# A change to a kernel

A Trainium2 kernel in raw Bass. Each change is traced through the code before it is run; then its result is given, and at the end why.

## The kernel

This version passes the check below. Parts that the changes do not touch are left out, as marked.

~~~python
from contextlib import ExitStack
import numpy as np
import concourse.bass as bass
from concourse import mybir
F32 = mybir.dt.float32
BF16 = mybir.dt.bfloat16
I32 = mybir.dt.int32
U32 = mybir.dt.uint32
ALU = mybir.AluOpType
ACT_FN = mybir.ActivationFunctionType
AX_X = mybir.AxisListType.X
P = 128
BATCH, SEQ, DIM = 4, 1024, 128
TOKENS = BATCH * SEQ
TILES = TOKENS // P
TPB = SEQ // P
BANK = 512
TPG = BANK // P
GROUPS = TILES // TPG
HEADS, HD = 16, 8
VW = HD + 1
EXPERTS, TOPK, HIDDEN = 8, 2, 256
LN_EPS, RMS_EPS = 1e-5, 1e-6
HALVES = 2
SIZES, FIRST = (20, 12, 16, 8, 8), (0, 20, 0, 16, 24)
ROUNDS = len(SIZES)
MOST = max(SIZES)
R_SIZE, R_FIRST, ROUND_OF = (20, 8, 4, 16, 8, 8), (0, 20, 28, 0, 16, 24), (0, 1, 1, 2, 3, 4)
R_AT = (0, 0, 8, 0, 0, 8)
STREAMED, OPENS, CLOSES = (1,), (1,), (0, 2, 3, 4, 5)
OTHER_ROWS = {3: (0,), 4: (0, 1), 5: (1, 2)}
REGION = SIZES[1] * P + P
BY_EXP = (3,)
UNIT = 2
SLOT_TILES = [size * TOPK + EXPERTS - 1 for size in SIZES]
MOST_SLOTS = max(SLOT_TILES)
UNITS = [(tiles + UNIT - 1) // UNIT for tiles in SLOT_TILES]
# ... lines 38 to 44 left out
HALF_OF, OFFSETS_OF = (0, 1, 0, 1, 1), (0, 1, 0, 1, 2)
BASE_TILE = (0, 0, 0, 0, SLOT_TILES[3])
HALF_SLOTS = [max(base + tiles for base, tiles, of in zip(BASE_TILE, SLOT_TILES, HALF_OF) if of == half) for half in range(HALVES)]
NG, NB, AHEAD, RING = 4, 2, 3, 8
EXPERT_COLS = 2 * HIDDEN + HIDDEN // P * DIM
# ... lines 50 to 56 left out
QK_ROWS = len(Q_PARTS) * HD
MAX_ROWS = 2
MAX_SCORE = 60.0
ROUND_UP, SHARE = 1.01, 1 / 32
STACK = 64
NEIGHBOUR = [(lane // HD ^ 1) * HD + lane % HD for lane in range(32)]
PAIRS = HEADS // 2
HPG = 4
# ... lines 65 to 72 left out
FIRST_MIXES, FIRST_AT = 4, {2: 0, 3: 48}
DVE_MIXES = 2
SIDE_MIXES = 2 * GROUPS - FIRST_MIXES
# ... lines 76 to 95 left out
        self.count, self.use, self.after, self.count_at = [0] * 8, {}, {}, {}
# ... lines 97 to 101 left out
        self.after[stage] = list(self.count)
# ... lines 103 to 163 left out
def turn_of(works, count=2):
# ... lines 165 to 192 left out
    first, second = list(first), list(second)
    out = first[:lag]
    first = first[lag:]
    while first or second:
        out += first[:1] + second[:1]
        first, second = first[1:], second[1:]
    return out
def route_part(r, first, last):
    yield OTHER, ("rroot", r, first * TPG, last * TPG)
    for at in range(first, last, 2):
        some = range(at, min(at + 2, last))
# ... lines 204 to 220 left out
    for piece in pieces:
# ... lines 222 to 248 left out
    for piece in k.start:
        if piece[0] in MIX_BANKS:
# ... lines 251 to 278 left out
        for piece in out:
# ... lines 280 to 322 left out
    for piece in [p for out in k.a_plan for p in out]:
# ... lines 324 to 333 left out
    if piece[0] in MIX_BANKS:
        return (piece[0], 1, piece[1])
    if piece[0] in ("xt", "norms", "bound", "max", "div", "turn", "proj"):
        return piece
    if piece[0] in ("lxt", "lz", "lv", "lkt", "lstate", "ldiv", "lturn", "lproj", "rext", "rscore", "rcount"):
        return piece
    return None
def plan_linear(k):
# ... lines 342 to 362 left out
        for piece in pieces:
# ... lines 364 to 367 left out
    for n in range(len(L_STEPS) + L_LAG):
        before, state, sums = [], None, None
# ... lines 370 to 406 left out
        if ("rplace", 3) in extra:
            scatters = transfers("scat", 3)
        fill(extra)
        k.l_plan.append((before, state, out, extra))
# ... lines 411 to 436 stand in the diff
    slots = [[] for _ in range(2 * (len(seq) + 3))]
# ... lines 438 to 449 stand in the diff
        for g in range(SIZES[r] // TPG):
            slots[(26 if r == one else begin[r] + 5) + 4 * g].append(("keep", r, g))
    back = 0
    for r in rounds[:-1]:
        back = max(back, begin[r + 1] + 6)
        for n, piece in enumerate(transfers("gath", r)[:LOOP_TILES[r] * TOPK]):
            slots[back + n].append(piece)
        for at in range(LOOP_TILES[r]):
            n = min(back + TOPK * at + 5, len(slots) - 1)
            slots[n].append(("cadd", r, at))
            if at % TPG == TPG - 1:
                slots[min(n + 1, len(slots) - 1)].append(("cstat" if one == 0 else "out", r, at // TPG))
                if one == 0:
                    slots[n + 2].append(("lfac", 0, at // TPG, 1))
                if one == 0 and at < 2 * TPG:
                    slots[n + 3].append(("lnorm", at // TPG))
        back += TOPK * LOOP_TILES[r]
# ... lines 467 to 473 stand in the diff
    plan = [(slots[2 * i], slots[2 * i + 1]) for i in range(len(seq) + 3)]
    k.e_plan[rounds] = plan
    for i, (first, second) in enumerate(plan):
        if i < len(seq):
            k.banks.fill(("egt",) + seq[i], 0)
        for piece in first:
# ... lines 480 to 485 left out
        for piece in second:
# ... lines 487 to 512 left out
def dve_norm_factors(V, k, tiles=slice(0, TILES)):
    dve_need(V, k, k.moments_done)
    V.tensor_scalar(k.var[:, tiles], k.moments[:, tiles, 1], LN_EPS, None, ALU.add).then_inc(k.root_in, 1)
    for some in root_parts(tiles):
# ... lines 517 to 522 left out
def pool_inverse_roots(G, k, parts):
    k.roots_given += 1
    G.wait_ge(k.root_in, k.roots_given)
    for out, var in parts:
        G.tensor_tensor(out, var, k.minus_half[:, 0:1].broadcast_to(var.shape), ALU.pow).then_inc(k.root_out, 1)
def pool_norm_factors(G, k, tiles):
    pool_inverse_roots(G, k, [(k.rstd[:, some], k.var[:, some]) for some in root_parts(tiles)])
def dve_normalise(V, k, g, out, ready):
    V.wait_ge(k.root_out, max(k.root_of[t] for t in range(g * TPG, (g + 1) * TPG)))
# ... lines 532 to 543 left out
def sp_load(S, k, t):
    tiles = t["x"].rearrange("(n p) c -> p n c", p=P)
# ... lines 546 to 551 left out
    for name in LATE_CONSTANTS:
        S.dma_start(k.const[name][:], t[name]).then_inc(k.late_in, 16)
def act_load(A, k, t):
    for name in MIX_CONSTANTS:
        A.dma_start(k.const[name][:], t[name]).then_inc(k.mix_in, 16)
    for name in ATTENTION_CONSTANTS:
        A.dma_start(k.const[name][:], t[name]).then_inc(k.attn_in, 16)
# ... lines 559 to 572 left out
    kind, g = piece[0], piece[1] if len(piece) > 1 else None
    if kind not in MIX_BANKS:
# ... lines 575 to 607 left out
def dve_mix(V, k, piece):
    d = k.mix
    kind, g = piece[0], piece[1] if len(piece) > 1 else None
# ... lines 611 to 626 left out
    elif kind == "shift":
        some = slice(DVE_MIXES * TPG, FIRST_MIXES * TPG)
        V.wait_ge(k.root_out, max(k.root_of[t] for t in range(some.start, some.stop)))
# ... lines 630 to 649 left out
    kind, g = piece[0], piece[1] if len(piece) > 1 else None
# ... lines 651 to 693 left out
    def side(piece):
        kind, j = piece[0], piece[1] if len(piece) > 1 else None
        if kind not in MIX_BANKS:
            return
        key = (kind, 1, j)
        bank, n = k.use[key]
        if kind == "mt":
            T.wait_ge(k.mix_xn, DVE_MIXES + j + 1)
            pe_turn_group(T, k, key, lambda i: side_areas(k, j)[0][:, i, :])
            return
        if n:
            T.wait_ge(k.free[bank], n)
        if kind == "mk":
            T.wait_ge(k.mix_inputs, j + 1)
            pe_product(T, k.ps[:, bank, :], w[:, 1, :], d.mixed_k, strips).then_inc(k.full[bank], 1)
        elif kind == "mr":
            T.wait_ge(k.mix_inputs, j + 1)
            for i in range(TPG):
                instruction = pe_product(T, k.ps[:, bank, i * P:(i + 1) * P], d.mixed_r[:, i * P:(i + 1) * P], w[:, 0, :], strips)
            instruction.then_inc(k.full[bank], 1)
        elif kind == "mv":
            T.wait_ge(k.mix_act, FIRST_MIXES + j + 1)
            for i in range(TPG):
                instruction = pe_product(T, k.ps[:, bank, i * P:(i + 1) * P], side_areas(k, j)[1][:, i * P:(i + 1) * P], w[:, 2, :],
                                         strips)
            instruction.then_inc(k.full[bank], 1)
# ... lines 720 to 722 left out
    def side(piece):
        kind, j = piece[0], piece[1] if len(piece) > 1 else None
        if kind == "x_stats":
            dve_mix(V, k, piece)
        elif kind == "mixed":
            dve_mix(V, k, ("ms", j))
        elif kind in ("factors", "x_factors"):
            dve_norm_factors(V, k, slice(piece[1], piece[2]))
        if kind not in ("mn", "mt", "mx", "mk", "mv", "ms"):
            return
        at = (j % 2) * BANK
        xt = d.xt[:, j // 2 % 2, :]
        bank, n = k.use.get((kind, 1, j), (None, None))
        if kind == "mn":
            dve_normalise(V, k, side_group(j), side_areas(k, j)[0], k.mix_xn)
        elif kind == "mt":
            V.wait_ge(k.full[bank], n + 1)
            V.tensor_copy(xt[:, 1 + at:1 + at + BANK], k.ps[:, bank, :]).then_inc(k.free[bank], 1)
        elif kind == "mx":
            V.wait_ge(k.mix_diff, j + 1)
            if j:
                r_bank, r_n = k.use["mr", 1, j - 1]
                V.wait_ge(k.full[r_bank], r_n + 1)
            V.scalar_tensor_tensor(d.mixed_k, d.difference, mus[:, 1:2], xt[:, at:at + BANK], ALU.mult, ALU.add)
            V.scalar_tensor_tensor(d.mixed_r[:, :], d.difference, mus[:, 0:1], xt[:, at:at + BANK], ALU.mult,
                                   ALU.add).then_inc(k.mix_inputs, 1)
        elif kind == "mk":
            V.wait_ge(k.full[bank], n + 1)
            V.tensor_scalar(side_areas(k, j)[1], k.ps[:, bank, :], 0.0, 0.5, ALU.max, ALU.mult).then_inc(k.free[bank], 1)
        elif kind == "mv":
            V.wait_ge(k.full[bank], n + 1)
            V.scalar_tensor_tensor(side_areas(k, j)[3], side_areas(k, j)[2], 1.0, k.ps[:, bank, :], ALU.add,
                                   ALU.mult).then_inc(k.free[bank], 1)
        elif kind == "ms":
            V.wait_ge(k.mix_added, FIRST_MIXES + j + 1)
            dve_statistics(V, k, side_group(j))
# ... lines 759 to 761 left out
    def side(piece):
        if piece[0] == "mr":
            j = piece[1]
            bank, n = k.use["mr", 1, j]
            A.wait_ge(k.full[bank], n + 1)
            A.activation(side_areas(k, j)[2], k.ps[:, bank, :], ACT_FN.Tanh, scale=0.5).then_inc(k.free[bank], 1)
# ... lines 768 to 770 left out
    def side(piece):
        kind, j = piece[0], piece[1] if len(piece) > 1 else None
        if kind in ("factors", "x_factors"):
            pool_norm_factors(G, k, slice(piece[1], piece[2]))
        elif kind == "md":
            at = (j % 2) * BANK
            xt = d.xt[:, j // 2 % 2, :]
            bank, n = k.use["mt", 1, j]
            G.wait_ge(k.free[bank], n + 1)
            G.tensor_tensor(d.difference, xt[:, 1 + at:1 + at + BANK], xt[:, at:at + BANK],
                            ALU.subtract).then_inc(k.mix_diff, 1)
        elif kind == "mk":
            bank, n = k.use["mk", 1, j]
            G.wait_ge(k.free[bank], n + 1)
            act = side_areas(k, j)[1]
            G.tensor_tensor(act, act, act, ALU.mult).then_inc(k.mix_act, 1)
        elif kind == "mv":
            bank, n = k.use["mv", 1, j]
            G.wait_ge(k.free[bank], n + 1)
            g = side_group(j)
            xg = k.x[:, g * TPG:(g + 1) * TPG, :].rearrange("p t c -> p (t c)")
            G.tensor_tensor(xg, xg, side_areas(k, j)[3], ALU.add).then_inc(k.mix_added, 1)
    return side
def pe_attention_side(T, k, strips=1):
    d, w = k.attn, k.const["qk_w"]
    def side(piece):
        kind, b = piece[0], piece[1] if len(piece) > 1 else None
# ... lines 798 to 800 left out
        elif kind == "rot" and piece[:4] in k.use:
            _, _, i, which, part = piece
# ... lines 803 to 821 left out
        elif kind == "val":
            _, _, half, part = piece
# ... lines 824 to 873 left out
    side = pe_attention_side(T, k)
    for piece in k.start:
# ... lines 876 to 879 left out
def pe_attention(T, k):
    d = k.attn
    side = pe_attention_side(T, k, HPG)
    T.wait_ge(k.a_filled, 1)
    T.wait_ge(k.a_blank, 16 * 4)
    def scores(n, b, half, group, kt):
# ... lines 886 to 893 left out
        for e in range(2):
# ... lines 895 to 898 left out
            for s in range(2):
                rows = slice(s * STACK, s * STACK + QK_ROWS + MAX_ROWS)
# ... lines 901 to 925 left out
        for piece in k.a_plan[n]:
# ... lines 927 to 934 left out
def pe_true_maxima(T, k, b):
# ... lines 936 to 938 left out
    with T.Fori(0, PAIRS):
        with T.Fori(0, TPB):
            T.wait_ge(k.true_laid, 1)
            T.sem_clear(k.true_laid)
            for s in range(2):
                rows = slice(s * STACK, s * STACK + QK_ROWS)
# ... lines 945 to 951 left out
def dve_true_maxima(V, k, b):
# ... lines 953 to 958 left out
    with V.Fori(0, PAIRS) as pair:
        with V.Fori(0, TPB) as qt:
            for s in range(2):
                rows = slice(s * STACK, s * STACK + QK_ROWS)
# ... lines 963 to 981 left out
def dve_attention_side(V, k):
    d, bias = k.attn, k.const["attn_b"]
    def side(piece):
        kind, b = piece[0], piece[1] if len(piece) > 1 else None
# ... lines 986 to 1029 left out
        elif kind == "cut" and piece[2] < 2:
            i, part = piece[1:]
# ... lines 1032 to 1083 left out
def dve_bound(V, k, b, bank, n):
    d, qk_head = k.attn, k.const["qk_head"]
    last, last_n = k.use["norms", b, 2 * HALVES - 1]
    V.wait_ge(k.free[last], last_n + 1)
# ... lines 1088 to 1112 left out
    side = dve_attention_side(V, k)
    for piece in k.start:
# ... lines 1115 to 1123 left out
    side = dve_attention_side(V, k)
# ... lines 1125 to 1129 left out
        for piece in k.a_plan[n]:
# ... lines 1131 to 1138 left out
def act_start(A, k):
    d = k.attn
    for piece in k.start:
# ... lines 1142 to 1149 left out
        if piece[0] == "cut":
            i, part = piece[1:]
# ... lines 1152 to 1160 left out
            else:
                A.wait_ge(k.a_less[s], 2 * (i // 2) + part)
# ... lines 1163 to 1185 left out
        for piece in k.a_plan[n]:
# ... lines 1187 to 1196 left out
    def side(piece):
        kind, b = piece[0], piece[1] if len(piece) > 1 else None
        if kind == "rot" and piece[3] == piece[4] == 1:
            i = piece[2]
            if b:
                G.wait_ge(k.a_turned, 4 * (b - 1) + i + 1)
            else:
                bank, n = k.use[piece[:4]]
                G.wait_ge(k.free[bank], n + 1)
            if 4 * b + i >= 2:
                G.wait_ge(k.a_parts, 4 * b + i - 1)
            G.tensor_tensor(d.roped[:, i % 2, :], *rotated(d, b, i), ALU.add).then_inc(k.a_roped, 1)
        elif kind == "proj":
            g = HALVES * b + piece[2]
            bank, n = k.use[piece]
            G.wait_ge(k.free[bank], n + 1)
            xg = k.x[:, g * TPG:(g + 1) * TPG, :]
            bias = k.const["attn_rows"][:, 1, :][:, None, :].broadcast_to([P, TPG, DIM])
            G.tensor_tensor(xg, xg, bias, ALU.add).then_inc(k.a_added, 1)
    return side
def pool_start(G, k):
    side = pool_attention_side(G, k)
    for piece in k.start:
# ... lines 1220 to 1222 left out
    side = pool_attention_side(G, k)
# ... lines 1224 to 1227 left out
        for piece in pieces:
# ... lines 1229 to 1246 left out
def sp_attention(S, k, expert_w):
# ... lines 1248 to 1259 left out
    def stack_parts(b, qk, pairs, done):
        for row, slot in enumerate(ROW_SLOTS[qk]):
            for s in range(2):
                source = k.dram["parts"][b % 2, qk, s, slot:slot + 2].rearrange("k (d r) t -> (k d) (r t)", r=PAIRS)
                rows = slice(s * STACK + 16 * row, s * STACK + 16 * (row + 1))
# ... lines 1265 to 1298 left out
    for slots in k.dram["slots"]:
        zero = k.zeros[:, 0:DIM][:, None, :].broadcast_to([P, slots.shape[0] // P, DIM])
        S.dma_start(slots.rearrange("(n p) c -> p n c", p=P), zero).then_inc(k.slots_zero, 16)
# ... lines 1302 to 1307 left out
    def side(piece):
        kind, r = piece[0], piece[1] if len(piece) > 1 else 0
        if kind == "rext":
            g = piece[2]
            T.wait_ge(k.e_xr, R_TILES_BEFORE[r] // TPG + g + 1)
            pe_turn_group(T, k, piece, lambda i: d.xr[:, R_FIRST[r] + g * TPG + i, :])
        elif kind == "rscore":
            g = piece[2]
            x_bank, x_n = k.use["rext", r, g]
            T.wait_ge(k.free[x_bank], x_n + 1)
            if (r, g) == (0, 0):
                T.wait_ge(k.router_ready, 1)
            bank, n = k.use[piece]
            if n:
                T.wait_ge(k.free[bank], n)
            for i in range(TPG):
                instruction = T.matmul(k.ps[:, bank, i * EXPERTS:(i + 1) * EXPERTS], d.xrt[:, g % 2, i * P:(i + 1) * P],
                                       k.router[:, :], start=True, stop=True)
            instruction.then_inc(k.full[bank], 1)
        elif kind == "rcount":
            bank, n = k.use[piece]
            T.wait_ge(k.e_both, r + 1)
            if n:
                T.wait_ge(k.free[bank], n)
            routes = R_SIZE[r] * EXPERTS
            flat = d.both[:, R_AT[r]:R_AT[r] + R_SIZE[r], :].rearrange("p t e -> p (t e)")
            T.matmul(k.ps[:, bank, 0:routes], k.before[:, :], flat, start=True, stop=True)
            T.matmul(k.ps[:, bank, routes:2 * routes], k.ones_bf[:, :], flat, start=True,
                     stop=True).then_inc(k.full[bank], 1)
    return side
def dve_route(V, k):
# ... lines 1339 to 1341 left out
    def then(instruction):
        dve_then(V, k, instruction)
    def side(piece):
        kind, r = piece[0], piece[1] if len(piece) > 1 else 0
        q = r % len(R_SIZE)
        size, own = R_SIZE[q], slice(R_AT[q], R_AT[q] + R_SIZE[q])
# ... lines 1348 to 1352 left out
        if kind == "rroot":
            some = slice(R_AT[r] + piece[2], R_AT[r] + piece[3])
# ... lines 1355 to 1361 left out
            for at in range(piece[2], piece[3], 2 * TPG):
                k.roots_due += 1
                k.route_root[r, at // TPG] = k.roots_due
# ... lines 1365 to 1371 stand in the diff
                t = R_FIRST[r] + at
                instruction = V.tensor_scalar(d.xr[:, t, :], k.x[:, t, :], k.moments[:, t, 0:1],
                                              d.root[:, 1, R_AT[r] + at:R_AT[r] + at + 1], ALU.subtract, ALU.mult)
# ... lines 1375 to 1381 left out
        elif kind == "rtop":
            c = piece[2]
            source = (score, scored2)[c]
            rev = k.const["rev_expert"][:, None, :].broadcast_to([P, size, EXPERTS])
            if c == 0:
                for due, near, tiles in k.keep_due:
                    V.wait_ge(k.root_out, due)
# ... lines 1389 to 1391 left out
                k.keep_due = []
                last, last_n = k.use["rscore", r, size // TPG - 1]
                V.wait_ge(k.free[last], last_n + 1)
# ... lines 1395 to 1400 stand in the diff
                then(V.scalar_tensor_tensor(scored2, hot[0], -3.0e38, score, ALU.mult, ALU.add))
            else:
                V.tensor_tensor(both, hot[0], hot[1], ALU.add).then_inc(k.e_both, 1)
                V.tensor_tensor(gap, top[:, 1, :], top[:, 0, :], ALU.subtract).then_inc(k.e_gap, 1)
        elif kind == "rcount":
# ... lines 1406 to 1408 left out
            V.tensor_copy(place.rearrange("p t e -> p (t e)"), k.ps[:, bank, 0:routes]).then_inc(k.free[bank], 1)
            then(V.tensor_tensor_scan(running.rearrange("p e t -> p (e t)"), total.rearrange("p e t -> p (e t)"),
                                      k.zeros[:, 0:routes], 0.0, ALU.add, ALU.add))
# ... lines 1412 to 1418 stand in the diff
                                         ALU.mult, ALU.add))
                V.tensor_tensor(d.count[:, :], running[:, :, size - 1], base[:, :, 0], ALU.subtract)
                then(V.tensor_tensor(d.first[:, :], d.stop[:, :], base[:, :, 0], ALU.subtract))
                V.tensor_tensor(d.stop[:, :], d.stop[:, :], d.count[:, :], ALU.add)
            else:
                then(V.tensor_tensor(d.count[:, :], running[:, :, size - 1], base[:, :, 0], ALU.subtract))
                then(V.tensor_scalar(d.count_i[:, :], d.count[:, :], float(P - 1), None, ALU.add))
                then(V.tensor_scalar(d.count_i[:, :], d.count_i[:, :], 7, None, ALU.arith_shift_right))
                then(V.tensor_copy(d.tiles[:, :], d.count_i[:, :]))
                then(V.tensor_tensor_scan(d.ends[:, :], d.tiles[:, :], k.zeros[:, 0:EXPERTS], 0.0, ALU.add, ALU.add))
# ... lines 1429 to 1442 stand in the diff
            tiles = SIZES[r]
            key, place = d.key[:, 0:tiles, :], d.place[:, 0:tiles, :]
            then(V.tensor_tensor(place, place, d.first[:, None, :].broadcast_to([P, tiles, EXPERTS]), ALU.subtract))
            for c in range(TOPK):
                then(V.tensor_tensor(key, place, d.hot[c][:, 0:tiles, :], ALU.mult))
                then(V.tensor_reduce(d.slot_f[:, 0:tiles, c], key, AX_X, ALU.add))
# ... lines 1449 to 1455 stand in the diff
            T8 = [P, tiles, EXPERTS]
            ended = d.ended[:, 0:tiles, :]
            then(V.tensor_tensor(ended, k.const["slot_tile"][:, 0:tiles, None].broadcast_to(T8),
                                 d.ends[:, None, :].broadcast_to(T8), ALU.is_ge))
            then(V.tensor_reduce(d.expert[:, 0:tiles], ended, AX_X, ALU.add))
            V.tensor_scalar(d.offsets[:, s, 0:tiles], d.expert[:, 0:tiles], float(EXPERTS - 1), float(EXPERT_COLS), ALU.min,
                            ALU.mult).then_inc(k.e_offsets, 1)
# ... lines 1463 to 1473 left out
        elif kind == "cadd":
# ... lines 1475 to 1477 left out
            V.wait_ge(k.e_back[i % RING], 16 * TOPK * (i // RING + 1))
# ... lines 1479 to 1484 left out
            V.wait_ge(k.e_merged, TILES_BEFORE[r] + (g + 1) * TPG)
            dve_statistics(V, k, FIRST[r] // TPG + g)
        elif kind == "lfac":
# ... lines 1488 to 1494 stand in the diff
        dve_then(V, k, instruction)
# ... lines 1496 to 1517 stand in the diff
        kind, r = piece[0], piece[1] if len(piece) > 1 else 0
        bank, n = k.use.get(piece, (None, None))
        if kind == "rext":
            g = piece[2]
            A.wait_ge(k.full[bank], n + 1)
            A.activation(d.xrt[:, g % 2, :], k.ps[:, bank, :], ACT_FN.Copy).then_inc(k.free[bank], 1)
        elif kind == "rweight":
            gap = d.gap[:, R_AT[r]:R_AT[r] + R_SIZE[r]]
            A.wait_ge(k.e_gap, r + 1)
            if r in BY_EXP:
                A.activation(gap, gap, ACT_FN.Exp).then_inc(k.e_gap_act, 1)
            else:
                A.activation(gap, gap, ACT_FN.Tanh, scale=0.5).then_inc(k.e_gap_act, 1)
        elif kind == "keep":
            g = piece[2]
            A.wait_ge(k.e_xr, TILES_BEFORE[r + 1] // TPG)
            A.wait_ge(k.keep_in, sum(of <= r for of in ROUND_OF))
            for t in range(FIRST[r] + g * TPG, FIRST[r] + (g + 1) * TPG):
                instruction = A.activation(k.x[:, t, :], k.x[:, t, :], ACT_FN.Identity, scale=d.keep[:, 0, t:t + 1],
                                           bias=d.keep[:, 1, t:t + 1])
            instruction.then_inc(k.e_kept, 1)
    return side
def pool_route(G, k):
    d = k.moe
    def side(piece):
        kind, r = piece[0], piece[1] if len(piece) > 1 else 0
        if kind == "rroot":
            first, last = R_AT[r] + piece[2], R_AT[r] + piece[3]
            parts = [slice(at, min(at + 2 * TPG, last)) for at in range(first, last, 2 * TPG)]
            some = slice(first, last)
# ... lines 1548 to 1552 left out
        elif kind == "scat":
# ... lines 1554 to 1556 left out
            if (at, c) == (0, 0):
                G.wait_ge(k.e_slots, r + 1)
                G.wait_ge(k.slots_zero, 16 * HALVES)
                if of in (2, 3):
                    for u in range(NG):
                        G.wait_ge(k.e_gather[u], 16 * gathered_through(of - 2, UNITS[of - 2] - NG + u))
# ... lines 1563 to 1567 left out
        elif kind == "gath":
            at, c = piece[2:]
            if (at, c) == (0, 0):
                for u in range(NG):
                    G.wait_ge(k.e_store[u], 16 * UNITS_BEFORE[r + 1] // NG)
                if r in STREAMED:
                    G.wait_ge(k.e_moved, STREAMED.index(r) + 1)
# ... lines 1575 to 1583 left out
    def side(piece):
        kind, r = piece[0], piece[1] if len(piece) > 1 else 0
        if kind == "out":
            g = piece[2]
            at = slice(FIRST[r] + g * TPG, FIRST[r] + (g + 1) * TPG)
            S.wait_ge(k.e_merged, TILES_BEFORE[r] + (g + 1) * TPG)
            S.dma_start(result[:, at, :], k.x[:, at, :]).then_inc(k.result_out, 16)
# ... lines 1591 to 1593 left out
    V.tensor_copy(k.before[:, :], k.const["before"][:, :])
    V.tensor_scalar(k.router[:, :], k.const["router"][:, :], k.const["norm_scale"][:, 0:1], None,
                    ALU.mult).then_inc(k.router_ready, 1)
def pe_loops(T, k, rounds):
    d, seq = k.loop, loop_units(rounds)
    sides = (pe_route(T, k), pe_side_mix(T, k), pe_linear_side(T, k), pe_attention_side(T, k))
    def side(piece):
        for one in sides:
            one(piece)
# ... lines 1603 to 1605 left out
    def offsets(r, u):
        if u == 0:
            T.wait_ge(k.e_offsets, r + 1)
# ... lines 1609 to 1649 left out
    for i, (first, second) in enumerate(k.e_plan[rounds]):
        if i < len(seq):
            turn(*seq[i])
        for piece in first:
# ... lines 1654 to 1658 left out
        for piece in second:
# ... lines 1660 to 1669 left out
def dve_loops(V, k, rounds):
    d, seq = k.loop, loop_units(rounds)
    sides = (dve_route(V, k), dve_side_mix(V, k), dve_linear_side(V, k), dve_attention_side(V, k))
    def side(piece):
        for one in sides:
            one(piece)
    def turn(r, u):
# ... lines 1677 to 1679 left out
        V.tensor_scalar(d.gt[:, u % NB, 0:width, :].rearrange("p i c -> p (i c)"), k.ps[:, bank, 0:width * P],
                        k.const["norm_scale"][:, 0:1], None, ALU.mult).then_inc(k.free[bank], 1)
# ... lines 1682 to 1690 left out
    def offsets(i):
        r, u = seq[i]
        if u == 0:
            V.wait_ge(k.e_offsets, r + 1)
# ... lines 1695 to 1709 left out
    offsets(2)
    for i, (first, second) in enumerate(k.e_plan[rounds]):
        if i < len(seq):
# ... lines 1713 to 1718 stand in the diff
            weights(i + 1)
        if 0 <= i - 1 < len(seq):
            hidden(*seq[i - 1])
            if i + 2 < len(seq):
                offsets(i + 2)
        for piece in second:
            side(piece)
def act_loops(A, k, rounds):
    d, seq = k.loop, loop_units(rounds)
    sides = (act_route(A, k), act_side_mix(A, k), act_linear_side(A, k))
    def side(piece):
        for one in sides:
            one(piece)
    w = k.expert_w.rearrange("p e c -> p (e c)")
    A.wait_ge(k.expert_in, 16)
    def weights(i):
        r, u = seq[i]
        if u == 0:
            A.wait_ge(k.e_offsets, r + 1)
# ... lines 1738 to 1753 left out
    for i, (first, second) in enumerate(k.e_plan[rounds]):
        for piece in first:
# ... lines 1756 to 1760 left out
        for piece in second:
# ... lines 1762 to 1772 left out
    seq = loop_units(rounds)
    sides = (pool_route(G, k), pool_side_mix(G, k), pool_linear_side(G, k), pool_attention_side(G, k))
    def side(piece):
        for one in sides:
            one(piece)
# ... lines 1778 to 1783 left out
def sp_loops(S, k, rounds, result):
    d, seq = k.loop, loop_units(rounds)
    side = sp_route(S, k, result)
    def rows_there(r):
        if r in STREAMED:
            S.wait_ge(k.e_offsets, r + 1)
        for q, of in enumerate(ROUND_OF):
            if of == r:
                S.wait_ge(k.e_scattered[q], 16 * TOPK * R_SIZE[q])
        if r == 0:
            S.wait_ge(k.mix_added, FIRST_MIXES + SIDE_MIXES - 1)
    def load(r, u):
# ... lines 1796 to 1800 left out
        if r in STREAMED:
            for i in range(unit_width(r, u)):
                j = u * UNIT + i
                row = S.value_load(k.moe.rows[0:1, STREAMED.index(r), j:j + 1], min_val=0, max_val=EXPERTS * REGION - P)
                S.dma_start(k.moe.gathered[:, u % NG, i, :], k.dram["slots"][HALF_OF[r]][bass.ds(row, P), :]).then_inc(k.e_gather[u % NG], 16)
        else:
            slots = k.dram["slots"][HALF_OF[r]][BASE_TILE[r] * P:(BASE_TILE[r] + SLOT_TILES[r]) * P].rearrange("(n p) c -> p n c", p=P)
            S.dma_start(k.moe.gathered[:, u % NG, 0:unit_width(r, u), :],
                        slots[:, u * UNIT:u * UNIT + unit_width(r, u), :]).then_inc(k.e_gather[u % NG], 16)
    def store(r, u):
        if u == 0 and r in (2, 3):
            for s in range(RING):
                S.wait_ge(k.e_back[s], 16 * TOPK * len(range(s, TILES_BEFORE[r - 1], RING)))
# ... lines 1814 to 1820 left out
    for i, (first, second) in enumerate(k.e_plan[rounds]):
        if i + AHEAD < len(seq):
            load(*seq[i + AHEAD])
        for piece in first:
# ... lines 1825 to 1827 left out
        for piece in second:
# ... lines 1829 to 1838 left out
def pe_linear_side(T, k):
# ... lines 1840 to 1842 left out
    def side(piece):
        kind, g = piece[0], piece[1] if len(piece) > 1 else None
# ... lines 1845 to 1862 left out
        elif kind == "lstate":
# ... lines 1864 to 1868 left out
            for gr in range(HEAD_GROUPS):
                rows, heads = slice(32 * gr, 32 * (gr + 1)), slice(gr * HPG, (gr + 1) * HPG)
# ... lines 1871 to 1904 left out
def pe_linear(T, k):
    d = k.lin
    side = pe_linear_side(T, k)
    def take(key):
        return pe_take(T, k, key)
    def scores(n, g, c):
# ... lines 1911 to 1919 left out
        for gr in range(HEAD_GROUPS):
            rows = slice(32 * gr, 32 * (gr + 1))
# ... lines 1922 to 1940 left out
    for piece in k.l_first:
        side(piece)
    for n in range(len(L_STEPS) + L_LAG):
        before, state, after, extra = k.l_plan[n]
        for piece in before:
# ... lines 1946 to 1950 left out
        for piece in after:
            side(piece)
        for piece in extra:
# ... lines 1954 to 1956 left out
    for piece in k.l_left:
        side(piece)
        route(piece)
def dve_linear_side(V, k):
    d = k.lin
    rows = k.const["lin_rows"]
    def side(piece):
        kind, g = piece[0], piece[1] if len(piece) > 1 else None
# ... lines 1965 to 1970 left out
        elif kind == "lv":
            V.wait_ge(k.full[bank], n + 1)
            v_bias = rows[:, 0, :].rearrange("p (h d) -> p h d", h=HEADS)
            V.tensor_tensor(d.v_heads[:, g % NQ, :, :, 0:HD],
                            k.ps[:, bank, :].rearrange("p (t h d) -> p t h d", t=TPG, h=HEADS),
                            v_bias[:, None, :, :].broadcast_to([P, TPG, HEADS, HD]), ALU.add).then_inc(k.free[bank], 1)
# ... lines 1977 to 2019 left out
def dve_masks(V, k):
    d = k.lin
    V.tensor_scalar(d.hide[:, :], k.ident[:, :], -3.0e38, None, ALU.mult)
    causal = k.const["causal"][:, None, :].broadcast_to([P, HPG, P])
    V.tensor_scalar(d.later[:, :, :], causal, -1.0, 1.0, ALU.mult, ALU.add)
def dve_linear(V, k):
    d = k.lin
    side = dve_linear_side(V, k)
# ... lines 2028 to 2032 left out
    for piece in k.l_first:
        side(piece)
    for n in range(len(L_STEPS) + L_LAG):
        before, state, after, extra = k.l_plan[n]
        for piece in before:
# ... lines 2038 to 2046 left out
        for piece in after:
            side(piece)
        for piece in extra:
            route(piece)
    for piece in k.l_left:
        side(piece)
        route(piece)
def act_linear_side(A, k):
    d = k.lin
    def side(piece):
        kind, g = piece[0], piece[1] if len(piece) > 1 else None
# ... lines 2058 to 2082 left out
        elif kind == "lmask":
            j = piece[2]
            A.wait_ge(k.l_q, g + 1)
            A.activation(d.qz[:, g % NM, :, j, :], d.q[:, g % NQ, :].rearrange("p (t c) -> p t c", t=TPG), ACT_FN.Copy,
                         scale=k.const["head_in_four"][:, j:j + 1]).then_inc(k.l_masked, 1)
# ... lines 2088 to 2097 left out
    side, route = act_linear_side(A, k), act_route(A, k)
    A.wait_ge(k.l_v_one, 1)
    for piece in k.l_first:
        side(piece)
    for n in range(len(L_STEPS) + L_LAG):
        before, _, after, extra = k.l_plan[n]
        for piece in before:
# ... lines 2105 to 2109 left out
        for piece in after:
            side(piece)
        for piece in extra:
# ... lines 2113 to 2118 left out
    for piece in k.l_left:
# ... lines 2120 to 2123 left out
    def side(piece):
        kind, g = piece[0], piece[1] if len(piece) > 1 else None
        if kind == "lkt":
            G.wait_ge(k.l_xn, g + 1)
            xg = k.x[:, g * TPG:(g + 1) * TPG, :]
            G.tensor_tensor(xg, xg, k.const["lin_rows"][:, 1, :][:, None, :].broadcast_to([P, TPG, DIM]),
                            ALU.add).then_inc(k.l_added, 1)
        elif kind == "lstate":
            u = g
            bank, n = k.use[piece]
            G.wait_ge(k.free[bank], n + 1)
            total = d.total[:, u % NST, :].rearrange("p (j c) -> p j c", j=HPG)[:, None, :, :].broadcast_to([P, HEAD_GROUPS, HPG, VW])
            G.tensor_tensor(d.state[:, (u + 1) % NST, :, :].rearrange("p (g j) c -> p g j c", j=HPG), total,
                            k.const["own_block"][:, :].rearrange("p (g j c) -> p g j c", g=HEAD_GROUPS, j=HPG),
                            ALU.mult).then_inc(k.l_state, 1)
    return side
def pool_linear(G, k):
    side, route = pool_linear_side(G, k), pool_route(G, k)
    for piece in k.l_first:
# ... lines 2143 to 2145 left out
        before, state, after, extra = k.l_plan[n]
        for piece in before + ([state] if state else []) + after:
            side(piece)
        for piece in extra:
# ... lines 2150 to 2152 left out
    for piece in k.l_left:
# ... lines 2154 to 2179 left out
    m.side = [[gathered[:, 0, :], gathered[:, 1, :], xrt[:, 0, :], xrt[:, 1, :]], [k.room[i][:, 0, :] for i in range(4)]]
# ... lines 2181 to 2221 left out
    d.count, d.tiles, d.first, d.ends = (d.sbuf(n, [P, EXPERTS]) for n in ("count", "tiles", "first", "ends"))
    d.count_i = d.sbuf("count_i", [P, EXPERTS], I32)
# ... lines 2224 to 2227 left out
    d.ended = counts[:, 0:MOST_SLOTS * EXPERTS].rearrange("p (n e) -> p n e", e=EXPERTS)
    d.expert = counts[:, MOST_SLOTS * EXPERTS:MOST_SLOTS * (EXPERTS + 1)]
    d.offsets = d.sbuf("offsets", [P, len(set(OFFSETS_OF)), MOST_SLOTS], I32)
# ... lines 2231 to 2264 left out
def macaron_kernel(nc, t):
    k = Kernel()
    with ExitStack() as ctx:
# ... lines 2268 to 2275 left out
        k.const = {name: sbuf("c_" + name, shape)
                   for group in (MIX_CONSTANTS, ATTENTION_CONSTANTS, LATE_CONSTANTS) for name, shape in group.items()}
        k.ident = k.const["ident"]
        k.router = sbuf("router_scaled", [P, EXPERTS])
        k.before, k.ones_bf, k.same_head = (sbuf(n, [P, P], BF16) for n in ("before_bf", "ones_bf", "same_head_bf"))
# ... lines 2281 to 2301 left out
        k.dram = {
            "parts": nc.dram_tensor("qk_parts", [2, 2, 2, SLOT_COUNT, STACK, SEQ], BF16, kind="Internal").ap(),
            "maxima": nc.dram_tensor("row_maxima", [BATCH, 2, P, P], BF16, kind="Internal").ap(),
            "slots": [nc.dram_tensor(f"slots{h}", [EXPERTS * REGION if h else HALF_SLOTS[h] * P, DIM], F32,
                                     kind="Internal").ap() for h in range(HALVES)],
            "results": [nc.dram_tensor(f"results{h}", [HALF_SLOTS[h] * P, DIM], F32, kind="Internal").ap() for h in range(HALVES)],
# ... lines 2308 to 2350 left out
        last = ROUNDS - 1
# ... lines 2352 to 2355 left out
        with nc.Block() as block:
# ... lines 2357 to 2361 left out
                pe_linear(T, k)
                pe_loops(T, k, LOOPS[1])
            @block.vector
            def _(V):
# ... lines 2366 to 2372 stand in the diff
                route = dve_route(V, k)
                for piece in k.e_last:
                    route(piece)
# ... lines 2376 to 2400 left out
            def _(S):
# ... lines 2402 to 2408 left out
                S.wait_ge(k.result_out, 16 * GROUPS)
# ... lines 2410 to 2412 left out
def constants():
# ... lines 2414 to 2423 left out
    return {
# ... lines 2425 to 2431 left out
        "slot_tile": np.tile(ar(MOST_SLOTS, dtype=f), (P, 1)),
# ... lines 2433 to 2436 left out
        "rev_expert": np.tile(ar(EXPERTS, 0, -1, dtype=f), (P, 1)),
    }
def layout(i):
# ... lines 2440 to 2446 left out
    def rows(*bs):
# ... lines 2448 to 2474 left out
~~~

## The check

Each version is built for the chip and then run in the instruction-level simulator with its race detector on. The run must end, and the outputs must be finite and agree with the reference within bounds. A version can fail by a data race, a semaphore race, a deadlock, NaN or inf, wrong values, a read of memory that it has not written, or a refusal by the build. The simulator fills memory that was never written with NaN and refuses most reads of bytes that still belong to an earlier tile. The race detector takes semaphore waits and drains, with what follows from them, as order. Queue order serves between TensorE's matmuls and transposes, except in the row-tile case below; on another engine it does not order a compute instruction's write after an earlier compute instruction's read, whatever the distance. It also counts as data races, when nothing orders them, two engines on one PSUM bank and 32-partition quadrant, reads included; two matmuls from different row tiles of one tiling mode into one bank and quadrant; and two Pool instructions in which different Q7 cores both read or both write the same 16 partitions, the cores being counted from each operand's start partition. A wait on an engine's compute instruction covers its earlier compute instructions. Most reads of SBUF or PSUM bytes last written under another tensor's name are refused, padding included.

## Change 1, to the kernel above

~~~diff
--- before.py
+++ after.py
@@ -411,26 +411,32 @@
         k.l_sums.append(sums)
     assert not any(routes)
     k.l_left = [piece for work in works for _, piece in work] + scatters
+    k.l_left.remove(("lstats", GROUPS - 1))
     fill(k.l_left)
 def unit_width(r, u):
     return min(UNIT, SLOT_TILES[r] - u * UNIT)
 def loop_units(rounds):
     return [(r, u) for r in rounds for u in range(UNITS[r])]
+HALF_TOPS = (1, 2, 4, 5)
 FIRST_CHAIN = (
     (0, ("div", BATCH - 1, GROUP_PAIRS - 1, HALVES - 1)), (2, ("turn", BATCH - 1, HALVES - 1)), (4, ("proj", BATCH - 1, HALVES - 1)),
     (6, ("stats", BATCH - 1, HALVES - 1)), (7, ("factors", TILES - TPG, TILES)), (9, ("mn", SIDE_MIXES - 1)),
-    (11, ("mt", SIDE_MIXES - 1)), (12, ("md", SIDE_MIXES - 1)), (13, ("mx", SIDE_MIXES - 1)), (15, ("mk", SIDE_MIXES - 1)),
-    (16, ("mr", SIDE_MIXES - 1)), (18, ("mv", SIDE_MIXES - 1)), (20, ("ms", SIDE_MIXES - 1)),
+    (12, ("mt", SIDE_MIXES - 1)), (14, ("md", SIDE_MIXES - 1)), (15, ("mx", SIDE_MIXES - 1)), (17, ("mk", SIDE_MIXES - 1)),
+    (18, ("mr", SIDE_MIXES - 1)), (19, ("mv", SIDE_MIXES - 1)), (20, ("ms", SIDE_MIXES - 1)),
     (1, ("rroot", 1, TPG, 2 * TPG)), (3, ("rnorm", 1, 1, 2)), (5, ("rext", 1, 1)), (6, ("rscore", 1, 1)),
-    (8, ("rtop", 1, 0)), (9, ("rtop", 1, 1)), (12, ("rcount", 1)), (12, ("rscan", 1)), (13, ("rplace", 1)), (15, ("rweight", 1)),
-    (21, ("rroot", 2, 0, TPG)), (23, ("rnorm", 2, 0, 1)), (24, ("rext", 2, 0)), (26, ("rscore", 2, 0)),
-    (27, ("rtop", 2, 0)), (28, ("rtop", 2, 1)), (31, ("rcount", 2)), (31, ("rscan", 2)), (32, ("rplace", 2)), (33, ("roff", 2)),
-    (34, ("rweight", 2)), (36, ("rmove", 2)))
+    (7, ("rtop", 1, 0)), (8, ("rpick", 1, 0)), (10, ("rtop", 1, 1)), (11, ("rpick", 1, 1)), (13, ("rcount", 1)),
+    (14, ("rscan", 1, 0)), (15, ("rscan", 1, 1)), (16, ("rplace", 1, 0)), (17, ("rplace", 1, 1)), (18, ("rweight", 1)),
+    (21, ("rroot", 2, 0, TPG)), (23, ("rnorm", 2, 0, 1)), (24, ("rext", 2, 0)), (25, ("rscore", 2, 0)),
+    (26, ("rtop", 2, 0)), (27, ("rpick", 2, 0)), (28, ("rtop", 2, 1)), (29, ("rpick", 2, 1)), (31, ("rcount", 2)),
+    (32, ("rscan", 2, 0)), (33, ("rscan", 2, 1)), (34, ("rplace", 2, 0)), (35, ("rplace", 2, 1)),
+    (36, ("roff", 2, 0)), (37, ("roff", 2, 1)), (38, ("roff", 2, 2)), (39, ("roff", 2, 3)), (41, ("rweight", 2)), (43, ("rmove", 2)))
 SECOND_CHAIN = (
-    (1, ("rroot", 5, 0, 2 * TPG)), (0, ("rtop", 4, 0)), (2, ("rtop", 4, 1)), (5, ("rcount", 4)), (5, ("rscan", 4)), (6, ("rplace", 4)),
-    (7, ("roff", 4)), (8, ("rweight", 4)), (4, ("rnorm", 5, 0, 2)), (7, ("rext", 5, 0)), (8, ("rext", 5, 1)), (9, ("rscore", 5, 0)), (10, ("rscore", 5, 1)),
-    (11, ("rtop", 5, 0)), (12, ("rtop", 5, 1)), (15, ("rcount", 5)), (15, ("rscan", 5)), (16, ("rplace", 5)), (17, ("roff", 5)),
-    (18, ("rweight", 5)))
+    (0, ("rtop", 4, 0)), (1, ("rpick", 4, 0)), (2, ("rtop", 4, 1)), (3, ("rpick", 4, 1)),
+    (5, ("rcount", 4)), (6, ("rscan", 4, 0)), (7, ("rscan", 4, 1)), (8, ("rplace", 4, 0)), (9, ("rplace", 4, 1)), (11, ("roff", 4)),
+    (12, ("rweight", 4)), (1, ("rroot", 5, 0, 2 * TPG)), (4, ("rnorm", 5, 0, 1)), (6, ("rnorm", 5, 1, 2)),
+    (8, ("rext", 5, 0)), (9, ("rext", 5, 1)), (10, ("rscore", 5, 0)), (11, ("rscore", 5, 1)),
+    (13, ("rtop", 5, 0)), (14, ("rpick", 5, 0)), (15, ("rtop", 5, 1)), (16, ("rpick", 5, 1)), (18, ("rcount", 5)),
+    (19, ("rscan", 5, 0)), (20, ("rscan", 5, 1)), (21, ("rplace", 5, 0)), (22, ("rplace", 5, 1)), (23, ("roff", 5)), (24, ("rweight", 5)))
 def plan_loops(k, rounds):
     one, seq = rounds[0], loop_units(rounds)
     begin = {r: 2 * seq.index((r, 0)) for r in rounds}
@@ -438,12 +444,14 @@
     chain, scats = (FIRST_CHAIN, (1, 2)) if one == 0 else (SECOND_CHAIN, (4, 5))
     for n, piece in chain:
         slots[n].append(piece)
+    if one == 2:
+        slots[0].insert(0, ("lstats", GROUPS - 1))
     scatters = []
     for n, out in enumerate(slots):
         out += scatters[:1]
         scatters = scatters[1:]
         for q in scats:
-            if ("rplace", q) in out:
+            if ("rplace", q, TOPK - 1) in out:
                 scatters = scatters + transfers("scat", q)
     assert not scatters
     for r in rounds:
@@ -467,7 +475,7 @@
     if one == 0:
         k.l_more = sorted(linear_prepare(0), key=lambda one: one[1][0] not in ("lxt", "lz", "lv"))
         for n, out in enumerate(slots):
-            if ("lnorm", 0) in [piece for some in slots[:n] for piece in some]:
+            if ("lnorm", 0) in [piece for some in slots[:max(n - 1, 0)] for piece in some]:
                 if k.l_more[0][1][0] not in ("lexp", "lln") or n >= 2 * (len(seq) + 1):
                     out.append(k.l_more.pop(0)[1])
         assert [work[0][1] for work in k.a_left] == [chain[0][1]]
@@ -1365,7 +1373,8 @@
             k.roots_due += 1
             k.keep_due.append((k.roots_due, root[:, 0, :], tiles))
         elif kind == "rnorm":
-            V.wait_ge(k.root_out, k.route_root[r, piece[2]])
+            root_at = (r, piece[2]) if (r, piece[2]) in k.route_root else (r, piece[2] - 1)
+            V.wait_ge(k.root_out, k.route_root[root_at])
             for earlier in OTHER_ROWS.get(r, ()) if piece[2] == 0 else ():
                 V.wait_ge(k.e_scattered[earlier], 16 * TOPK * R_SIZE[earlier])
             for at in range(piece[2] * TPG, piece[3] * TPG):
@@ -1395,6 +1404,11 @@
             then(V.tensor_reduce(top[:, c, :], source, AX_X, ALU.max))
             then(V.tensor_tensor(key, source, bc(top[:, c, :]), ALU.is_equal))
             then(V.tensor_tensor(key, key, rev, ALU.mult))
+            if r not in HALF_TOPS:
+                side(("rpick", r, c))
+        elif kind == "rpick":
+            c = piece[2]
+            rev = k.const["rev_expert"][:, None, :].broadcast_to([P, size, EXPERTS])
             then(V.tensor_reduce(pick, key, AX_X, ALU.max))
             then(V.tensor_tensor(hot[c], rev, bc(pick), ALU.is_equal))
             if c == 0:
@@ -1412,7 +1426,9 @@
             then(V.tensor_tensor(base, running, total, ALU.subtract))
         elif kind == "rscan":
             bank, n = k.use["rcount", r]
-            if ROUND_OF[r] in STREAMED:
+            if r in HALF_TOPS and piece[2] == 1:
+                pass
+            elif ROUND_OF[r] in STREAMED:
                 if r in OPENS:
                     region = REGION
                     then(V.tensor_scalar(d.stop[:, :], k.const["rev_expert"][:, :], -float(region), float(EXPERTS * region),
@@ -1429,14 +1445,22 @@
                 then(V.tensor_tensor(d.first[:, :], d.ends[:, :], d.tiles[:, :], ALU.subtract))
                 then(V.tensor_scalar(d.first[:, :], d.first[:, :], float(P), float(BASE_TILE[ROUND_OF[r]] * P), ALU.mult, ALU.add))
                 then(V.tensor_tensor(d.first[:, :], d.first[:, :], base[:, :, 0], ALU.subtract))
+            if r in HALF_TOPS and piece[2] == 0:
+                return
             then(V.tensor_tensor(base, base, d.first[:, :, None].broadcast_to([P, EXPERTS, size]), ALU.add))
             V.wait_ge(k.free[bank], n + 1)
             then(V.tensor_tensor(place, place, base.rearrange("p e t -> p t e"), ALU.add))
         elif kind == "rplace":
             slots = slice(R_FIRST[r], R_FIRST[r] + size)
-            for c in range(TOPK):
+            if r in HALF_TOPS:
+                cs = (piece[2],)
+            else:
+                cs = range(TOPK)
+            for c in cs:
                 then(V.tensor_tensor(key, place, hot[c], ALU.mult))
                 then(V.tensor_reduce(d.slot_f[:, 0:size, c], key, AX_X, ALU.add))
+            if cs[-1] < TOPK - 1:
+                return
             V.tensor_copy(d.slot[:, slots, :], d.slot_f[:, 0:size, :]).then_inc(k.e_slots, 1)
         elif kind == "rmove":
             r = ROUND_OF[r]
@@ -1449,7 +1473,7 @@
             V.tensor_copy(d.home[:, FIRST[r]:FIRST[r] + tiles, :], d.slot_f[:, 0:tiles, :]).then_inc(k.e_moved, 1)
         elif kind == "roff":
             if ROUND_OF[r] in STREAMED:
-                dve_tile_rows(V, k, ROUND_OF[r])
+                dve_tile_rows(V, k, ROUND_OF[r], piece[2])
                 return
             r = ROUND_OF[r]
             s, tiles = OFFSETS_OF[r], SLOT_TILES[r]
@@ -1488,7 +1512,7 @@
             first = FIRST[r] + piece[2] * TPG
             dve_norm_factors(V, k, slice(first, first + piece[3] * TPG))
     return side
-def dve_tile_rows(V, k, r):
+def dve_tile_rows(V, k, r, part):
     d, tiles, region = k.moe, SLOT_TILES[r], REGION
     s, last = STREAMED.index(r), EXPERTS - 1
     def then(instruction):
@@ -1496,22 +1520,26 @@
     T7 = [P, tiles, last]
     ended, rows = d.ended[:, 0:tiles, 0:last], d.row_f[:, 0:tiles]
     slot_tile, rev = k.const["slot_tile"][:, 0:tiles], k.const["rev_expert"][:, :]
-    then(V.scalar_tensor_tensor(d.count[:, :], rev, float(region), d.stop[:, :], ALU.mult, ALU.add))
-    then(V.tensor_scalar(d.count_i[:, :], d.count[:, :], float(P - 1 - EXPERTS * region), None, ALU.add))
-    then(V.tensor_scalar(d.count_i[:, :], d.count_i[:, :], 7, None, ALU.arith_shift_right))
-    then(V.tensor_copy(d.tiles[:, :], d.count_i[:, :]))
-    then(V.tensor_tensor_scan(d.ends[:, :], d.tiles[:, :], k.zeros[:, 0:EXPERTS], 0.0, ALU.add, ALU.add))
-    then(V.tensor_tensor(d.first[:, :], d.ends[:, :], d.tiles[:, :], ALU.subtract))
-    then(V.tensor_scalar(d.first[:, :], d.first[:, :], -float(P), float(EXPERTS * region), ALU.mult, ALU.add))
-    then(V.scalar_tensor_tensor(d.first[:, :], rev, -float(region), d.first[:, :], ALU.mult, ALU.add))
-    V.tensor_tensor(d.count[:, 0:last], d.first[:, 1:EXPERTS], d.first[:, 0:last], ALU.subtract)
-    then(V.tensor_tensor(ended, slot_tile[:, :, None].broadcast_to(T7), d.ends[:, None, 0:last].broadcast_to(T7), ALU.is_ge))
-    then(V.tensor_reduce(d.expert[:, 0:tiles], ended, AX_X, ALU.add))
-    then(V.tensor_tensor(ended, ended, d.count[:, None, 0:last].broadcast_to(T7), ALU.mult))
-    then(V.tensor_reduce(rows, ended, AX_X, ALU.add))
-    then(V.scalar_tensor_tensor(rows, slot_tile, float(P), rows, ALU.mult, ALU.add))
-    then(V.tensor_scalar(d.rows[:, s, 0:tiles], rows, d.first[:, 0:1], d.stop[:, last:EXPERTS], ALU.add, ALU.min))
-    V.tensor_scalar(d.offsets[:, OFFSETS_OF[r], 0:tiles], d.expert[:, 0:tiles], float(EXPERT_COLS), None, ALU.mult).then_inc(k.e_offsets, 1)
+    if part == 0:
+        then(V.scalar_tensor_tensor(d.count[:, :], rev, float(region), d.stop[:, :], ALU.mult, ALU.add))
+        then(V.tensor_scalar(d.count_i[:, :], d.count[:, :], float(P - 1 - EXPERTS * region), None, ALU.add))
+        then(V.tensor_scalar(d.count_i[:, :], d.count_i[:, :], 7, None, ALU.arith_shift_right))
+        then(V.tensor_copy(d.tiles[:, :], d.count_i[:, :]))
+        then(V.tensor_tensor_scan(d.ends[:, :], d.tiles[:, :], k.zeros[:, 0:EXPERTS], 0.0, ALU.add, ALU.add))
+    elif part == 1:
+        then(V.tensor_tensor(d.first[:, :], d.ends[:, :], d.tiles[:, :], ALU.subtract))
+        then(V.tensor_scalar(d.first[:, :], d.first[:, :], -float(P), float(EXPERTS * region), ALU.mult, ALU.add))
+        then(V.scalar_tensor_tensor(d.first[:, :], rev, -float(region), d.first[:, :], ALU.mult, ALU.add))
+    elif part == 2:
+        V.tensor_tensor(d.count[:, 0:last], d.first[:, 1:EXPERTS], d.first[:, 0:last], ALU.subtract)
+        then(V.tensor_tensor(ended, slot_tile[:, :, None].broadcast_to(T7), d.ends[:, None, 0:last].broadcast_to(T7), ALU.is_ge))
+        then(V.tensor_reduce(d.expert[:, 0:tiles], ended, AX_X, ALU.add))
+        then(V.tensor_tensor(ended, ended, d.count[:, None, 0:last].broadcast_to(T7), ALU.mult))
+    else:
+        then(V.tensor_reduce(rows, ended, AX_X, ALU.add))
+        then(V.scalar_tensor_tensor(rows, slot_tile, float(P), rows, ALU.mult, ALU.add))
+        then(V.tensor_scalar(d.rows[:, s, 0:tiles], rows, d.first[:, 0:1], d.stop[:, last:EXPERTS], ALU.add, ALU.min))
+        V.tensor_scalar(d.offsets[:, OFFSETS_OF[r], 0:tiles], d.expert[:, 0:tiles], float(EXPERT_COLS), None, ALU.mult).then_inc(k.e_offsets, 1)
 def act_route(A, k):
     d = k.moe
     def side(piece):
@@ -1713,6 +1741,8 @@
             turn(*seq[i])
         for piece in first:
             side(piece)
+        if seq[0] == (0, 0) and i == UNITS[0] + 1:
+            dve_masks(V, k)
         if i == 1:
             weights(1)
         if 1 < i + 1 < len(seq):
@@ -2366,7 +2396,6 @@
                 dve_start(V, k)
                 dve_attention(V, k)
                 attention_over(V, k)
-                dve_masks(V, k)
                 dve_loops(V, k, LOOPS[0])
                 dve_linear(V, k)
                 dve_loops(V, k, LOOPS[1])
~~~

### Trace

1. Hunks in order.
 - `plan_linear`: takes `("lstats", GROUPS - 1)` out of `k.l_left`.
 - Chains: `rtop` splits into `rtop`/`rpick`, `rscan` into parts 0/1, `rplace` into c = 0/1, `roff 2` into four parts; slots move; `HALF_TOPS = (1, 2, 4, 5)`.
 - `plan_loops`: inserts `lstats` at slot 0 for `one == 2`; scatter trigger keyed on `("rplace", q, TOPK - 1)`; `k.l_more` starts one slot later.
 - `rnorm`: falls back to an earlier `k.route_root` key.
 - `dve_route`: new `rpick`; early returns in `rscan`, `rplace`; `roff` passes `piece[2]`.
 - `dve_tile_rows`: four parts.
 - `dve_loops`/main: `dve_masks` moves into loops 0, at `i == UNITS[0] + 1`.

2. Constants. SIZES (20,12,16,8,8) give SLOT_TILES 47, 31, 39, 23, 23 and UNITS 24, 16, 20, 12, 12. The chain labels place LOOPS[0] on rounds from 0 and LOOPS[1] on rounds from 2. If LOOPS[0] = (0,1), seq has 40 units and 86 slots; the chain ends at slot 43, so it fits. LOOPS[1] = (2,3,4) has 44 units.

3. `rpick` uses `key`, `pick`, `hot`, `score`, `scored2`, `top`. Question: are these fixed views or per-call? `dve_route.side` recomputes `q`, `size`, `own` for each piece; `key`, `place`, `score` come from the left-out lines before `if kind == "rroot"`, which precede every branch, since `rcount` and `rplace` use `place`, `running`, `key` with no local definition. So `rpick` sees the same views as `rtop`. In `rpick`, `scored2` is the output and `rev` is redefined. `source` is not needed. In `rtop`, `rev` stays for `key * rev`. Every name has a definition.

4. Does another DVE piece overwrite `key` between `rtop` and `rpick`? Round 1: `rtop` 7, `rpick` 8, `rtop` 10, `rpick` 11, `rcount` 13. Other route pieces on DVE in between: `rroot`/`rnorm` for 2 start at 21. `keep` runs on ACT. `cadd`, `cstat`, `lfac` from `begin[1] + 6` = 54 on. Round 2 runs 21 to 43, so before those. `rmove` at 43 uses `d.key`, `d.place`, `d.slot_f`, `d.first`, `d.hot`, which is the area of R_AT rows. The pair is not interleaved with another user of `key`.

5. `keep_due` is consumed in `rtop` with c = 0. `rroot` appends to it. `rroot` for round 2 at 21, `rtop` 2 at 26: same relation as 21 and 27. In the second chain `rroot` 5 is at slot 1, after `rtop` 4 at slot 0; slot order puts 4's `rtop` first, as before (0 against 1). `rtop` for 5 at 13 waits `root_out`.

6. `rnorm` 5 split into (0,1) and (1,2). `rroot` 5 covers 0..2*TPG = 8 tiles; its loop steps by 8, so only `route_root[5, 0]` exists. Key (5,1) is missing and falls to (5,0): the same count covers all eight tiles. For `rnorm 1,1,2`, `rroot 1, TPG, 2*TPG` gives `route_root[1,1]`, found directly. For round 0 multi-part routes that earlier passed the lookup, the key exists still. The `OTHER_ROWS` wait is only for `piece[2] == 0`, and queue order on DVE puts it ahead of part 1. `e_xr` increments sit in left-out lines; `pe_route` waits `R_TILES_BEFORE[r] // TPG + g + 1`, a per-group count, and `rext` 5,0 at 8 and 5,1 at 9 follow both `rnorm` pieces.

7. `rscan`. Part 0 for streamed r = 1, 2: `d.stop` on OPENS r = 1, `count`, `first`, then `d.stop += count`, return. Part 1: `pass`, then the tail with `base`, `V.wait_ge(k.free[bank], n + 1)` and `place`. Does the order need a semaphore between `d.first` and its reader? The `first` write is inside `then`. The last `d.stop` add has no wait and is read in r = 2's `rscan` part 0 or in `roff` part 0; between lies a chain of `then` instructions, and a wait on a later DVE instruction covers earlier ones. Hazard: `d.stop` writes after reading `d.count`, whose write has no `then` of its own, but the following `then(... d.first ...)` covers it. Unchanged. For r = 4, 5, non-streamed, part 0 ends with `first`; part 1 does the tail. `R_SIZE` and `bank` are the same keys. `piece[2]` for r = 0 and 3 is not evaluated, because `r in HALF_TOPS` short-circuits.

8. Between the `rscan` parts, does anything overwrite `d.first`, `base` or `place`? Slots 14/15 and 32/33: other DVE work is `mx`, linear pieces, `turn`, `hidden`, `weights`. `mix` areas include `m.side = [[gathered..., xrt...], [k.room[i]...]]`; `room` holders are side areas 2 and 3, as before. `key`'s area aliasing with mix buffers is not printed.

9. `rplace`. Part 0 does c = 0 and returns since `cs[-1]` = 0 < 1. Part 1: c = 1, then `d.slot` copy and `e_slots` inc. One increment per round remains. `d.slot_f` column 0 survives between the parts: slots 16/17, 34/35, 8/9, 21/22 hold no other `slot_f` writer. For r = 0 and 3, `cs = range(2)`, `cs[-1]` = 1, no return. In `plan_linear` the test `("rplace", 3) in extra` matches an unchanged tuple.

10. Engines other than DVE: `act_route` `rweight` waits `e_gap >= r + 1`; `e_gap` now comes in `rpick` c = 1, at slot 11 against `rweight` 18. `pe_route` `rcount` waits `e_both >= r + 1`, from `rpick` at 11 against 13. For r = 0 and 3, `rtop` calls `side(("rpick", r, c))` inline, same stream. Rounds past `len(R_SIZE)`, if any, use `q`; not shown. Pool `scat` waits `e_slots`. No other engine reads `rpick`. Does `bank_key` or `k.banks.fill` treat an unknown kind? The printed list ends `return None`, and `rcount` stays `("rcount", r)`. 

11. Scatter planning: `scatters` for r = 1: `rplace` part 1 at slot 17, `transfers("scat", 1)` of 8 tiles × 2 = 16 if by R_SIZE, slots 18 to 33. Round 2: trigger at 35, 4 × 2 = 8 transfers, slots 36 to 43. Round 1's units begin at slot 48, with loads AHEAD = 3 units earlier: i = 21, slots 42/43. `load(1, 0)` is issued at i = 21 before `first`, and `rows_there(1)` waits `e_offsets >= 2` and `e_scattered[1]`, `e_scattered[2]`. `roff` part 3 is at slot 39 (i = 19) and scats end at slot 43, the second half of i = 21.

12. Does SP's wait at i = 21 deadlock? SP blocks on Pool's scat at slot 43, whose Pool-side prerequisites include `e_slots`, which DVE raises. SP's other duties blocked meanwhile: stores from (0,19) on and loads, and Pool's stream up to slot 43 waits on earlier units and on DVE's pieces. Loads through i + 3 = 23 were issued already by i = 20. The store of unit 19 or so follows compute with a lag of a few steps. DVE's progress to i = 17 (slot 35) is all that `e_slots` needs. No cycle closes.

13. `e_offsets` consumers: `offsets(r, u)` in DVE: at iteration i it calls `offsets(i + 2)`, so (1,0), index 24, at i = 22, after slots 44's `first`; the wait `e_offsets >= 2` is on DVE itself, whose `roff` part 3 was at i = 19. PE's and ACT's waits for (1,0) come from DVE too. In the second loop, `roff` 4 (r = 3) is at slot 11 and `roff` 5 at 23, far before unit index 20. `rmove` at slot 43 reads `d.first` left by `roff` parts 1: no `rscan` comes between 37 and 43. 

14. `roff` parts share `d.count`, `d.ends`, `d.first`, `ended`. Part 2 starts with `V.tensor_tensor(d.count...)` without `then`, followed by the `is_ge` with `then`, which covers it before the multiply. Within part 3 the order is as before. `d.ended` and `d.expert` are views of `counts`, whose other users sit in left-out lines; between slots 36 and 39 the only new neighbours are mix-free units and loop work. `rmove` uses `place`, `key` after. `rplace`, which reads `d.place`, is finished at 35.

15. `FIRST_CHAIN` mix chain: `mn` 9, `mt` 12, `md` 14, `mx` 15, `mk` 17, `mr` 18, `mv` 19, `ms` 20. PE handles `mk` after DVE `mx`, one slot or more apart: `mk` PE waits `mix_inputs` of slot 15. `mr` PE at 18; ACT tanh at 18; `mv` PE at 19 waits `mix_act` by Pool `mk` at 17. DVE `mv` at 19 waits `full[bank]` from PE at 19, and reads `areas[2]` written by ACT tanh at 18. The DVE wait shown is only `full[bank]` of `mv`; does it cover ACT's tanh? PE's `mv` waits `free[bank]` for its own bank when n is nonzero; that orders tanh only when `mv` reuses the bank. The semaphores are the same as before unless banks differ; `k.use` comes from `banks.fill`. The bank choice for `mr` and `mv` is in left-out lines.

16. `rroot 2` at 21 needs `ms` 20's statistics on x tiles 28..31, and `mix_added` waits precede: same as before. SP `load` for round 1 does not alter this.

17. `lstats` move. Formerly `l_left` on DVE computed group 7 statistics via linear pieces; now in loops 1 slot 0, before `rtop 4`. Does `dve_loops` dispatch `lstats`? `sides` includes `dve_linear_side`; PE, ACT and Pool sides for linear ones ignore kinds not matched, with ACT, PE and Pool loops also carrying linear sides except ACT's own and SP's `sp_route`. Consumer of `moments` for group 7: `rroot 5` at slot 1, covering R_FIRST[5] = 24, tiles 24..31, which is group 6 and 7. It comes after slot 0. `k.l_left.remove` must find the tuple; `k.l_left` lists `piece for work in works`, and an `lstats` piece of the last group must still be unplaced, which the printed lines do not show.

18. `rroot 5` reads moments written by `lstats` at slot 0: with `rtop 4` and its many `then` instructions between? The insert puts `lstats` at index 0 of slot 0, then `rtop 4` follows. `dve_need(V, k, k.moments_done)` style waits appear in `dve_norm_factors`, so statistics record a completion count. `lstats` itself waits on the final `x` update (`l_added`/projection); `dve_linear_side` carries those waits. Does ACT's `keep` or Pool touch x tiles 28..31 before that? `keep` for r = 2 at slot 26 and later, with an `e_xr` wait; group 7 is in round 4.

19. `lstats` reads the `lproj` result. With the block's other left pieces kept, PE and DVE still do `lproj` in `l_left`. Bank accounting: `lstats` is not in the printed bank kinds, so `fill` is indifferent.

20. `dve_masks` at i = 25 of loops 0 (`UNITS[0] + 1`). It writes `d.hide` and `d.later`. Previously before all of loops 0. First readers: linear scores `later`/`hide` on PE. Does `k.l_more` work, now begun inside loops 0, use them? It includes `lxt`, `lz`, `lv`, and `lexp`, `lln` late, at slots after `("lnorm", 0)`. `lnorm` is placed at slots[n + 3] following `cadd` 3 at n = back + 6 + 5: back = 54, TOPK*3 + 5 = 11, so n = 65, `lnorm` at 68, i = 34. The masks at i = 25 precede it. Are the bytes of `d.hide`/`d.later` shared with anything used in loops after i = 25 or by attention? The old position, right after `attention_over`, hints at freed attention space, and a later time only shrinks conflict unless loop buffers share it, which the earlier write would have met as well: contents had to survive loops 0. Writing later under the same name makes prior use by loops 0's attention leftovers (slots 0 to 6) safer. `causal` and `ident` are constants with earlier waits. PE's view of `later` is ordered by a DVE count in later pieces.

21. The `max(n - 1, 0)` change delays `l_more` by one slot: start at n = 70. Count of remaining slots to 85: 16; the `lexp`/`lln` gate begins at n = 82. `k.l_more[0][1][0]` on an empty list would raise `IndexError`; a later start makes emptying less likely. A nonempty remainder being carried into `plan_linear` is not printed.

22. Weighing. Each split keeps its single increments (`e_slots`, `e_gap`, `e_both`, `e_offsets`), data views hold between parts, and the SP wait at i = 21 closes without a cycle. The riskiest new accesses are the scratch kept across slots (`key`, `d.ended`) and `mv` reading ACT's tanh; the first is closed by the absence of other writers in those slots, and the second rests on the same waits as before. A pass is forecast, with the unseen `l_more` and bank choice as residue.

Verdict before the run: it passes the check (chance of passing: 72 in 100).

### Result

The version passed the check.

## Why change 1 passed

A near version deadlocked:

~~~text
DeadlockException: Deadlock detected!
simulate(): machine quiescent with 15 timeline(s) still parked — deadlock:
  Core 0: PE waits for DVE, DVE waits for PE.
  The program has branches, so an instruction said to be still to come may never run.
  Core 0: PE is stuck at I-4507 (EventSemaphore, just before kernel.py:546): l_xn (Sem214) is 0 and must be >= 1. DVE I-14263 (Tensor
~~~

From that version to this one (the hunks that bear on the fault; 5 others are left out):

~~~diff
--- before.py
+++ after.py
@@ -472,5 +476,5 @@
         k.l_more = sorted(linear_prepare(0), key=lambda one: one[1][0] not in ("lxt", "lz", "lv"))
         for n, out in enumerate(slots):
-            if ("lnorm", 0) in [piece for some in slots[:n - 1] for piece in some]:
+            if ("lnorm", 0) in [piece for some in slots[:max(n - 1, 0)] for piece in some]:
                 if k.l_more[0][1][0] not in ("lexp", "lln") or n >= 2 * (len(seq) + 1):
                     out.append(k.l_more.pop(0)[1])
~~~

The easiest place to break is the planner's test for when linear preparation may start: `if ("lnorm", 0) in [piece for some in slots[:max(n - 1, 0)] for piece in some]:`. The near version had `slots[:n - 1]`. By Python's slice rule, at n = 0 that is `slots[:-1]`, every slot but the last. With LOOPS[0] taken as (0, 1), begin[1] is 48, back is 54, the `cadd` for at = 3 falls in slot 65 and `("lnorm", 0)` in slot 68, inside that slice. So the test held at n = 0 and one `k.l_more` piece, sorted to begin with `lxt`, `lz` or `lv`, went into slot 0. From n = 1 the two forms agree.

The message fits: PE is stuck because "l_xn (Sem214) is 0 and must be >= 1", while DVE waits for PE. Likely the pair is that early piece on PE and DVE work before slot 68, where `lnorm` would raise `l_xn`; the raising line is left out. With `max`, n = 0 gives an empty slice and the first piece comes at n = 70, after the norm. The deciding rule comes from the code's slicing and in-order queues; the message confirms it. The split route pieces keep one `e_slots`, `e_gap`, `e_both` and `e_offsets` increment each.

On a chip. No chip run of this version is shown, and a pass in the simulator leaves that open.

The trace in hindsight. Step 21 came nearest: its start at n = 70 and 16 remaining slots recount correctly, and step 20 rightly puts `lnorm` at slot 68. But it never tested n = 0, the trip that `max` protects, so the pass was reached without the main risk being closed.

Step 8 is false in "`room` holders are side areas 2 and 3": the second list of `m.side` holds four room areas, `range(4)`. It is also false in listing "linear pieces" as DVE work at slots 14/15 and 32/33: nothing linear is in `FIRST_CHAIN`, and `k.l_more` starts at n = 70. Step 17 is false in "except ACT's own": `act_loops` includes `act_linear_side(A, k)`.

Steps 8, 14, 15, 17, 20 and 21 leaned on left-out lines. The pass settles, in the simulator only, the `lstats` removal, the scratch kept between parts, the tanh order before `mv`, and the mask move; for `l_more` it shows that popping it raised no `IndexError`.

To carry over. When a change shifts a planner's slice bound by one, evaluate the slice at the first index: in Python `slots[:n - 1]` at n = 0 takes nearly the whole list and can schedule a consumer ahead of its producer.
